# A change to a kernel

A Trainium2 kernel in Tile for eight cores. Each change is traced through the code before it is run; then its result is given, and at the end why.

## The inputs

From the reference program:

~~~python
kernel_name = 'mk_flamingo_gated_d1_seqx_r4_1268f4'
~~~

The reference program's inputs, by name, type and shape, before any split over the cores:

~~~text
x: bfloat16 [32, 112, 256]
ctx_1024: bfloat16 [32, 375, 256]
g_xattn: bfloat16 [1]
g_ffn: bfloat16 [1]
L0_xattn_ln_m_g: bfloat16 [256]
L0_xattn_ln_m_b: bfloat16 [256]
L0_xattn_ln_l_g: bfloat16 [256]
L0_xattn_ln_l_b: bfloat16 [256]
L0_xattn_Wq: bfloat16 [256, 1024]
L0_xattn_Wkv: bfloat16 [256, 2048]
L0_xattn_Wout: bfloat16 [1024, 256]
L0_ffn_gate_w: bfloat16 [256, 8]
L0_ffn_w1: bfloat16 [8, 256, 1024]
L0_ffn_b1: bfloat16 [8, 1024]
L0_ffn_w2: bfloat16 [8, 1024, 256]
L0_ffn_b2: bfloat16 [8, 256]
~~~

## The kernel

This version passes the check below.

~~~python
import math
from contextlib import ExitStack
import concourse.bass as bass
import concourse.tile as tile
from concourse import mybir
F32 = mybir.dt.float32
BF = mybir.dt.bfloat16
U32 = mybir.dt.uint32
I32 = mybir.dt.int32
ALU = mybir.AluOpType
ACT = mybir.ActivationFunctionType
AX = mybir.AxisListType
PSUM = bass.MemoryType.PSUM
NB, LQ, LC, D = 4, 112, 375, 256
H, DH, INNER = 16, 64, 1024
E, F = 8, 1024
EPS = 1e-5
W = 2 * LQ
CORES = ("core_a", "core_b", "hbm")
def input_shard_spec():
    return {"x": (CORES, None, None), "ctx_1024": (CORES, None, None)}
def kernel(tc, ins, outs):
    nc = tc.nc
    x, ctx = ins["x"], ins["ctx_1024"]
    wq, wkv, wout = ins["L0_xattn_Wq"], ins["L0_xattn_Wkv"], ins["L0_xattn_Wout"]
    gate_w, w1, b1, w2, b2 = (ins["L0_ffn_" + k] for k in ("gate_w", "w1", "b1", "w2", "b2"))
    out = outs[0]
    with tc.sbuf_pool(name="const", bufs=1) as cp, ExitStack() as stack, \
            tc.tile_pool(name="psum", bufs=2, space=PSUM) as pp:
        mp = stack.enter_context(tc.sbuf_pool(name="moe", bufs=1))
        wp = stack.enter_context(tc.sbuf_pool(name="work", bufs=2))
        att = ExitStack()
        ap = att.enter_context(tc.sbuf_pool(name="att", bufs=1))
        ctx_sb = [cp.tile([125, 3, D], BF, name=f"ctx{b}") for b in range(NB)]
        x_sb = cp.tile([LQ, NB, D], BF, name="x_sb")
        wkv_sb = cp.tile([128, 2, 2 * INNER], BF, name="wkv_sb")
        wq_sb = cp.tile([128, 2, INNER], BF, name="wq_sb")
        wout_sb = cp.tile([128, 8, D], BF, name="wout_sb")
        lnv = cp.tile([128, 8], BF, name="lnv")
        gg = cp.tile([128, 2], BF, name="gg")
        w1_sb = [cp.tile([128, 2, F], BF, name=f"w1_{e}") for e in range(E)]
        w2_sb = [cp.tile([128, 8, D], BF, name=f"w2_{e}") for e in range(E)]
        gate_sb = cp.tile([128, 2, E], BF, name="gate_sb")
        b1_sb = cp.tile([128, F], BF, name="b1_sb")
        b2_sb = cp.tile([128, D], BF, name="b2_sb")
        ident = cp.tile([128, 128], BF, name="ident")
        nc.gpsimd.memset(ident[:], 1.0)
        nc.gpsimd.affine_select(out=ident[:], in_=ident[:], compare_op=ALU.is_equal, fill=0.0,
                                base=0, pattern=[[-1, 128]], channel_multiplier=1)
        mhalf = cp.tile([128, 4], F32, name="mhalf")
        nc.gpsimd.memset(mhalf[:], -0.5)
        wkv_v = wkv[:, :].rearrange("(k p) n -> p k n", p=128)
        nc.sync.dma_start(out=ctx_sb[0][:], in_=ctx[0].rearrange("(c p) d -> p c d", p=125))
        nc.scalar.dma_start(out=x_sb[:], in_=x[:, :, :].rearrange("b p d -> p b d"))
        for i, (q, n) in enumerate(((nc.sync, "ln_m_g"), (nc.scalar, "ln_m_b"), (nc.gpsimd, "ln_l_g"),
                                    (nc.gpsimd, "ln_l_b"))):
            q.dma_start(out=lnv[:, 2 * i:2 * i + 2],
                        in_=ins["L0_xattn_" + n][:].rearrange("(k p) -> p k", p=128))
        nc.sync.dma_start(out=wkv_sb[:, :, INNER:], in_=wkv_v[:, :, INNER:])
        nc.scalar.dma_start(out=wq_sb[:], in_=wq[:, :].rearrange("(k p) n -> p k n", p=128))
        for b in range(1, NB):
            if b == 2:
                nc.sync.dma_start(out=wkv_sb[:, :, 0:INNER], in_=wkv_v[:, :, 0:INNER])
            nc.sync.dma_start(out=ctx_sb[b][:], in_=ctx[b].rearrange("(c p) d -> p c d", p=125))
        nc.gpsimd.dma_start(out=gg[:, 0:1], in_=ins["g_xattn"][:].partition_broadcast(128))
        nc.gpsimd.dma_start(out=gg[:, 1:2], in_=ins["g_ffn"][:].partition_broadcast(128))
        nc.sync.dma_start(out=wout_sb[:], in_=wout[:, :].rearrange("(k p) n -> p k n", p=128))
        nc.gpsimd.dma_start(out=gate_sb[:], in_=gate_w[:, :].rearrange("(k p) e -> p k e", p=128))
        for e in range(E):
            nc.sync.dma_start(out=w1_sb[e][:], in_=w1[e].rearrange("(k p) n -> p k n", p=128))
            nc.sync.dma_start(out=w2_sb[e][:], in_=w2[e].rearrange("(k p) n -> p k n", p=128))
        lng = cp.tile([128, 8], F32, name="lng")
        mone = cp.tile([128, 1], F32, name="mone")
        iota8 = cp.tile([128, E], F32, name="iota8")
        tg = cp.tile([128, 2], F32, name="tg")
        iotaW = cp.tile([128, W], BF, name="iotaW")
        iotaF = cp.tile([128, 2 * W], BF, name="iotaF")
        ones = cp.tile([LQ, 128], BF, name="ones")
        upper = cp.tile([LQ, LQ], BF, name="upper")
        sel = cp.tile([128, E, W], BF, name="sel")
        euler = cp.tile([128, 1], F32, name="euler")
        warm = cp.tile([128, 1], F32, name="warm")
        nc.scalar.activation(out=warm[:], in_=mhalf[:, 0:1], func=ACT.Exp)
        x1 = cp.tile([LQ, NB, D], F32, name="x1")
        hi = cp.tile([128, NB, D], BF, name="hi")
        grs = [cp.tile([128, E], F32, name=f"gr{b}") for b in range(NB)]
        ixf = cp.tile([LQ, NB, 2], F32, name="ixf")
        wv = cp.tile([LQ, NB, 2], F32, name="wv")
        mem = cp.tile([LQ, NB, 2, E], BF, name="mem")
        rec = cp.tile([128, NB * H], F32, name="rec")
        KT = [ap.tile([128, 8, 504], BF, name=f"KT{i}") for i in range(2)] * 2
        QT = [ap.tile([128, 8, LQ], BF, name=f"QT{i}") for i in range(2)] * 2
        V = [ap.tile([125, 4, H, DH + 1], BF, name=f"V{i}") for i in range(2)] * 2
        for i in range(2):
            nc.gpsimd.memset(KT[i][:, :, 487:504], 0.0)
            nc.gpsimd.memset(V[i][:, :, :, DH:DH + 1], 1.0)
        KS = [(0, 125), (125, 125), (250, 125), (375, 112)]
        def layer_stats(mv, src, j):
            st = wp.tile([128, 6], F32, name="bnst", bufs=4)
            p = src.shape[0]
            nc.vector.bn_stats(out=st[0:p, :], in_=src)
            nc.vector.bn_aggr(out=mv[0:p, j, :], in_=st[0:p, :])
        xnTs = {}
        xmv = cp.tile([LQ, NB, 2], F32, name="xmv")
        xrs = cp.tile([LQ, NB], F32, name="xrs")
        def latent_stats(lo, hi_):
            for b in range(max(lo, 2) if lo else 0, hi_):
                layer_stats(xmv, x_sb[:, b, :], b)
            nc.vector.tensor_scalar(out=xrs[:, lo:hi_], in0=xmv[:, lo:hi_, 1], scalar1=1.0 + EPS,
                                    scalar2=EPS * EPS, op0=ALU.mult, op1=ALU.add)
            nc.gpsimd.tensor_tensor(out=xrs[:, lo:hi_], in0=xrs[:, lo:hi_], in1=mhalf[0:LQ, 0:hi_ - lo], op=ALU.pow)
        def norm(b):
            mv = wp.tile([128, 3, 2], F32, name="mv")
            for c in range(3):
                layer_stats(mv, ctx_sb[b][:, c, :], c)
                yield
            rs = wp.tile([128, 3], F32, name="rs")
            nc.vector.tensor_scalar(out=rs[0:125, :], in0=mv[0:125, :, 1], scalar1=EPS, scalar2=None, op0=ALU.add)
            nc.gpsimd.tensor_tensor(out=rs[0:125, :], in0=rs[0:125, :], in1=mhalf[0:125, 0:3], op=ALU.pow)
            if b == 0:
                latent_stats(0, 1)
                layer_stats(xmv, x_sb[:, 1, :], 1)
            yield
            xn = ap.tile([125, 4, D], BF, name="xn")
            for c in range(4):
                p = KS[c][1]
                src = ctx_sb[b][:, c, :] if c < 3 else x_sb[:, b, :]
                m, r = (mv[0:p, c, 0:1], rs[0:p, c:c + 1]) if c < 3 else (xmv[:, b, 0:1], xrs[:, b:b + 1])
                eng = nc.vector if b < 2 else nc.gpsimd
                eng.tensor_scalar(out=xn[0:p, c, :], in0=src, scalar1=m, scalar2=r, op0=ALU.subtract, op1=ALU.mult)
            if b == 0:
                nc.vector.tensor_copy(out=lng[:], in_=lnv[:])
                latent_stats(1, NB)
            yield
            xnT = xnTs[b] = ap.tile([128, 2, 487], BF, name=f"xnT{b % 2}")
            for k in range(2):
                pt = pp.tile([128, 4, 128], BF, name="mm", bufs=3)
                for c in range(4):
                    p = KS[c][1]
                    nc.tensor.transpose(pt[:, c, 0:p], xn[0:p, c, k * 128:(k + 1) * 128], ident[0:p, 0:p])
                for o, i_, m in ((xnT[:, k, 0:LC].rearrange("p (c n) -> p c n", c=3), pt[:, 0:3, 0:125], 0),
                                 (xnT[:, k, LC:487], pt[:, 3, 0:LQ], 4)):
                    if k:
                        nc.vector.tensor_scalar(out=o, in0=i_, scalar1=lng[:, m + 1:m + 2],
                                                scalar2=lng[:, m + 3:m + 4], op0=ALU.mult, op1=ALU.add)
                    else:
                        nc.scalar.activation(out=o, in_=i_, func=ACT.Identity, scale=lng[:, m:m + 1],
                                             bias=lng[:, m + 2:m + 3])
            yield
        def proj_q(b, g):
            pq = pp.tile([128, 4, LQ], F32, name="mm", bufs=3)
            for j in range(4):
                i = 4 * g + j
                for k in range(2):
                    nc.tensor.matmul(pq[:, j, :], lhsT=wq_sb[:, k, i * 128:(i + 1) * 128], rhs=xnTs[b][:, k, LC:487],
                                     start=k == 0, stop=k == 1)
            nc.vector.tensor_copy(out=QT[b][:, 4 * g:4 * g + 4, :], in_=pq[:])
        def proj_k(b, i):
            pk = pp.tile([128, 512], F32, name="mm", bufs=3)
            for k in range(2):
                nc.tensor.matmul(pk[:, 0:487], lhsT=wkv_sb[:, k, i * 128:(i + 1) * 128], rhs=xnTs[b][:, k, :],
                                 start=k == 0, stop=k == 1)
            nc.vector.tensor_copy(out=KT[b][:, i, 0:487], in_=pk[:, 0:487])
        def proj_v(b, u):
            c, n = u // 2, u % 2
            s, p = KS[c]
            pv = pp.tile([128, 512], F32, name="mm", bufs=3)
            for k in range(2):
                nc.tensor.matmul(pv[0:p, :], lhsT=xnTs[b][:, k, s:s + p],
                                 rhs=wkv_sb[:, k, INNER + n * 512:INNER + (n + 1) * 512],
                                 start=k == 0, stop=k == 1)
            src = pv[0:p, :].rearrange("p (h d) -> p h d", d=DH)
            if b == 0 and u % 2:
                nc.vector.tensor_copy(out=V[b][0:p, c, n * 8:(n + 1) * 8, 0:DH], in_=src)
            else:
                nc.scalar.copy(out=V[b][0:p, c, n * 8:(n + 1) * 8, 0:DH], in_=src)
        def project(b):
            for i in range(8):
                if i % 4 == 0:
                    proj_q(b, i // 4)
                proj_k(b, i)
                proj_v(b, i)
                yield
        PT = [ap.tile([128, 2 * 448 + 16], BF, name=f"PT{i}") for i in range(3)]
        for t in PT:
            nc.gpsimd.memset(t[:, 896:], 0.0)
        osbs, pos = {}, {}
        def scores(b, i):
            psc = pp.tile([128, 2, 512], F32, name="s")
            for c in range(4):
                s, p = KS[c]
                for hh in range(2):
                    r = slice(hh * 64, hh * 64 + 64)
                    nc.tensor.matmul(psc[:, hh, c * LQ:(c + 1) * LQ], lhsT=KT[b][r, i, s:s + 128],
                                     rhs=QT[b][r, i, :], start=True, stop=True)
            nc.scalar.activation(out=PT[i % 3][:, 0:896].rearrange("p (h n) -> p h n", h=2), in_=psc[:, :, 0:448],
                                 func=ACT.Exp, scale=DH ** -0.5)
        def values(b, i):
            if i == 0:
                osbs[b] = wp.tile([LQ, H, DH], BF, name="osb")
            if i % 2 == 0:
                pos[b] = pp.tile([128, 4, DH + 1], F32, name="o", bufs=1)
            po, g = pos[b], i // 2
            for hh in range(2):
                h = 2 * i + hh
                for c in range(4):
                    p = KS[c][1]
                    o = hh * 448 + c * LQ
                    nc.tensor.matmul(po[:, h % 4, :], lhsT=PT[i % 3][0:p, o:o + 128], rhs=V[b][0:p, c, h, :],
                                     start=c == 0, stop=c == 3)
            if i % 2 == 1:
                rc = rec[0:LQ, b * H + 4 * g:b * H + 4 * g + 4]
                nc.vector.reciprocal(out=rc, in_=po[0:LQ, :, DH])
                nc.vector.tensor_tensor(out=osbs[b][:, 4 * g:4 * g + 4, :], in0=po[0:LQ, :, 0:DH],
                                        in1=rc.unsqueeze(2).to_broadcast([LQ, 4, DH]), op=ALU.mult)
        def after(b):
            pt = pp.tile([128, 8, LQ], BF, name="mm", bufs=3)
            of = osbs[b][:].rearrange("p h d -> p (h d)")
            for i in range(8):
                nc.tensor.transpose(pt[:, i, :], of[:, i * 128:(i + 1) * 128], ident[0:LQ, 0:LQ])
            oT = wp.tile([128, 8, LQ], BF, name="oT", bufs=1)
            nc.vector.tensor_copy(out=oT[:], in_=pt[:])
            yield
            pa = pp.tile([128, D], F32, name="mm", bufs=3)
            for i in range(8):
                nc.tensor.matmul(pa[0:LQ, :], lhsT=oT[:, i, :], rhs=wout_sb[:, i, :], start=i == 0, stop=i == 7)
            nc.vector.scalar_tensor_tensor(out=x1[:, b, :], in0=pa[0:LQ, :], scalar=tg[0:LQ, 0:1], in1=x_sb[:, b, :],
                                           op0=ALU.mult, op1=ALU.add)
            mv = wp.tile([128, 1, 2], F32, name="mv2")
            layer_stats(mv, x1[:, b, :], 0)
            rs = wp.tile([128, 1], F32, name="rs2")
            nc.gpsimd.tensor_scalar(out=rs[0:LQ, :], in0=mv[0:LQ, :, 1], scalar1=1.0, scalar2=EPS,
                                    op0=ALU.mult, op1=ALU.add)
            nc.gpsimd.tensor_tensor(out=rs[0:LQ, :], in0=rs[0:LQ, :], in1=mhalf[0:LQ, 0:1], op=ALU.pow)
            yield
            xf = wp.tile([LQ, D], F32, name="xf", bufs=1)
            nc.vector.tensor_scalar(out=xf[:], in0=x1[:, b, :], scalar1=mv[0:LQ, 0, 0:1], scalar2=rs[0:LQ, :],
                                    op0=ALU.subtract, op1=ALU.mult)
            lo = wp.tile([LQ, D], BF, name="lo", bufs=1)
            nc.vector.tensor_copy(out=hi[0:LQ, b, :], in_=xf[:])
            nc.vector.tensor_tensor(out=lo[:], in0=xf[:], in1=hi[0:LQ, b, :], op=ALU.subtract)
            yield
            pt = pp.tile([128, 2, 2, LQ], BF, name="mm", bufs=3)
            for j, src in enumerate((hi[0:LQ, b, :], lo[:])):
                for k in range(2):
                    nc.tensor.transpose(pt[:, j, k, :], src[:, k * 128:(k + 1) * 128], ident[0:LQ, 0:LQ])
            xT = wp.tile([128, 2, 2, LQ], BF, name="xT", bufs=1)
            nc.vector.tensor_copy(out=xT[:], in_=pt[:])
            yield
            pl = pp.tile([128, E], F32, name="mm", bufs=3)
            for n in range(4):
                nc.tensor.matmul(pl[0:LQ, :], lhsT=xT[:, n // 2, n % 2, :], rhs=gate_sb[:, n % 2, :],
                                 start=n == 0, stop=n == 3)
            lg = wp.tile([LQ, E], F32, name="lg")
            nc.vector.tensor_copy(out=lg[:], in_=pl[0:LQ, :])
            mx = wp.tile([LQ, 8], F32, name="mx")
            ix = wp.tile([LQ, 8], U32, name="ix")
            nc.vector.max(out=mx[:], in_=lg[:])
            nc.vector.max_index(out=ix[:], in_max=mx[:], in_values=lg[:])
            nc.vector.tensor_copy(out=ixf[:, b, :], in_=ix[:, 0:2])
            w0, w1_ = wv[:, b, 0:1], wv[:, b, 1:2]
            nc.gpsimd.tensor_tensor(out=w1_, in0=mx[:, 1:2], in1=mx[:, 0:1], op=ALU.subtract)
            nc.gpsimd.tensor_tensor(out=w1_, in0=euler[0:LQ, :], in1=w1_, op=ALU.pow)
            nc.gpsimd.tensor_scalar(out=w0, in0=w1_, scalar1=1.0, scalar2=None, op0=ALU.add)
            nc.gpsimd.tensor_tensor(out=w0, in0=w0, in1=mone[0:LQ, :], op=ALU.pow)
            nc.gpsimd.tensor_tensor(out=w1_, in0=w1_, in1=w0, op=ALU.mult)
            yield
            t = wp.tile([LQ, 2, E], BF, name="t8")
            nc.vector.tensor_scalar(out=t[:, 0, :], in0=iota8[0:LQ, :], scalar1=ixf[:, b, 0:1], scalar2=None,
                                    op0=ALU.is_equal)
            nc.vector.tensor_scalar(out=t[:, 1, :], in0=iota8[0:LQ, :], scalar1=ixf[:, b, 0:1],
                                    scalar2=-2.0 if b % 2 else 0.0, op0=ALU.is_gt, op1=ALU.add)
            nc.vector.scalar_tensor_tensor(out=mem[:, b, 0, :], in0=iota8[0:LQ, :], scalar=ixf[:, b, 1:2],
                                           in1=t[:, 0, :], op0=ALU.is_equal, op1=ALU.add)
            nc.vector.scalar_tensor_tensor(out=mem[:, b, 1, :], in0=iota8[0:LQ, :], scalar=ixf[:, b, 1:2],
                                           in1=t[:, 1, :], op0=ALU.is_gt, op1=ALU.add)
            yield
        yrs = [mp.tile([128, 2, 256], BF, name=f"yr{i}") for i in range(2)]
        shapes, starts = {}, {}
        xgs = [mp.tile([128, E, 2, 256], BF, name=f"xg{g}") for g in range(2)]
        CTs = [mp.tile([LQ, 2, 4, LQ], BF, name=f"CT{g}") for g in range(2)]
        css = [mp.tile([1, 2, E], I32, name=f"cs{g}") for g in range(2)]
        G = mp.tile([128, 2, E, W], BF, name="G")
        PE, SC, VE = nc.tensor, nc.scalar, nc.vector
        ENG = mybir.EngineType
        def onehots(b):
            r = b % 2
            pr = pp.tile([128, E], F32, name="mm", bufs=3)
            nc.tensor.matmul(pr[0:LQ, :], lhsT=upper[:], rhs=mem[:, b, 0, :], start=True, stop=not r)
            if r:
                nc.tensor.matmul(pr[0:LQ, :], lhsT=ones[:, 0:LQ], rhs=mem[:, b - 1, 0, :], start=False, stop=True)
                pc = pp.tile([128, 2, E], F32, name="mm", bufs=3)
                nc.tensor.matmul(pc[:], lhsT=ones[:], rhs=mem[:, b - 1, :, :], start=True, stop=False)
                nc.tensor.matmul(pc[:], lhsT=ones[:], rhs=mem[:, b, :, :], start=False, stop=True)
            nc.vector.scalar_tensor_tensor(out=grs[b][0:LQ, :], in0=pr[0:LQ, :], scalar=1.0, in1=mem[:, b, 0, :],
                                           op0=ALU.add, op1=ALU.mult)
            if r:
                cs = css[b // 2]
                nc.vector.tensor_scalar(out=cs[:, 0, :], in0=pc[0:1, 0, :], scalar1=1.0, scalar2=float(W),
                                        op0=ALU.max, op1=ALU.min)
                nc.vector.tensor_scalar(out=cs[:, 1, :], in0=pc[0:1, 1, :], scalar1=float(W), scalar2=float(2 * W),
                                        op0=ALU.add, op1=ALU.min)
                if b == 1:
                    registers(0)
            for e in range(E):
                nc.vector.tensor_scalar(out=G[:, r, e, :], in0=iotaW[:], scalar1=grs[b][:, e:e + 1],
                                        scalar2=None, op0=ALU.is_equal)
                if e % 4 == 3:
                    yield
        def registers(g):
            cs = css[g]
            _, vals = nc.values_load_multi_w_load_instructions(
                cs[0:1, 0, :], engines=[ENG.PE, ENG.Activation, ENG.DVE], min_val=1, max_val=W,
                skip_runtime_bounds_check_because="clamped on the vector engine")
            _, starts[g] = nc.values_load_multi_w_load_instructions(
                cs[0:1, 1, :], engines=[ENG.DVE], min_val=0, max_val=2 * W,
                skip_runtime_bounds_check_because="clamped on the vector engine")
            sh = []
            for q, dims in ((PE, []), (SC, [(256, 4)]), (VE, [(256, 2)])):
                regs = [q.shape_register(8 * g + e) for e in range(E)]
                for e in range(0, E, 4):
                    q.move_shape(regs[e:e + 4], [[(1, v)] + dims for v in vals[e:e + 4]])
                sh.append(regs)
            shapes[g] = list(zip(*sh))
        def gather(g, e):
            xg, sh = xgs[g], shapes[g]
            px = pp.tile([128, 2, 256], F32, name="mm", bufs=3)
            for k in range(2):
                for r in range(2):
                    nc.tensor.matmul(px[:, k, 0:W].shape_from_register(sh[e][0]),
                                     lhsT=hi[:, 2 * g + r, k * 128:(k + 1) * 128],
                                     rhs=G[:, r, e, :].shape_from_register(sh[e][0]), start=r == 0, stop=r == 1)
            nc.vector.tensor_copy(out=xg[:, e, :, 0:W].shape_from_register(sh[e][2]),
                                  in_=px[:, :, 0:W].shape_from_register(sh[e][2]))
        def gathers(g):
            for e in range(E):
                gather(g, e)
                if e % 4 == 3:
                    yield
        def placement(g):
            b0, b1_ = 2 * g, 2 * g + 1
            pr = pp.tile([128, 2, E], F32, name="mm", bufs=3)
            for r, b in enumerate((b0, b1_)):
                nc.tensor.matmul(pr[0:LQ, r, :], lhsT=upper[:], rhs=mem[:, b, 0, :], start=True, stop=False)
                if r:
                    nc.tensor.matmul(pr[0:LQ, r, :], lhsT=ones[:, 0:LQ], rhs=mem[:, b0, 0, :], start=False, stop=False)
                nc.tensor.matmul(pr[0:LQ, r, :], lhsT=ones[:, 0:LQ], rhs=mem[:, b0, 1, :], start=False, stop=False)
                nc.tensor.matmul(pr[0:LQ, r, :], lhsT=ones[:, 0:LQ], rhs=mem[:, b1_, 1, :], start=False, stop=True)
            pos = mp.tile([LQ, 2, 2], F32, name="pos")
            junk = mp.tile([LQ, E], F32, name="junk")
            for r, b in enumerate((b0, b1_)):
                for j in range(2):
                    nc.vector.scalar_tensor_tensor(out=junk[:], in0=iota8[0:LQ, :], scalar=ixf[:, b, j:j + 1],
                                                   in1=pr[0:LQ, r, :], op0=ALU.is_equal, op1=ALU.mult,
                                                   accum_out=pos[:, r, j:j + 1])
            yield
            CT = CTs[g]
            for r, b in enumerate((b0, b1_)):
                ga = mp.tile([LQ, 2, 2 * W], BF, name="ga")
                for j in range(2):
                    nc.vector.tensor_scalar(out=ga[:, j, :], in0=iotaF[0:LQ, :], scalar1=pos[:, r, j:j + 1],
                                            scalar2=wv[:, b, j:j + 1], op0=ALU.is_equal, op1=ALU.mult)
                gw = mp.tile([LQ, 2 * W], BF, name="gw")
                nc.vector.tensor_tensor(out=gw[:], in0=ga[:, 0, :], in1=ga[:, 1, :], op=ALU.add)
                yield
                pc = pp.tile([128, 4, LQ], BF, name="mm", bufs=3)
                for c in range(4):
                    nc.tensor.transpose(pc[0:LQ, c, :], gw[:, c * LQ:(c + 1) * LQ], ident[0:LQ, 0:LQ])
                nc.scalar.copy(out=CT[:, r, :, :], in_=pc[0:LQ, :, :])
        def both(*gs):
            live = list(gs)
            while live:
                for g in list(live):
                    if next(g, g) is g:
                        live.remove(g)
                    else:
                        yield
        def tail(b):
            yield from after(b)
            yield from onehots(b)
        def constants():
            nc.gpsimd.memset(mone[:], -1.0)
            nc.gpsimd.iota(iota8[:], pattern=[[1, E]], base=0, channel_multiplier=0,
                           allow_small_or_imprecise_dtypes=True)
            nc.gpsimd.iota(iotaW[:], pattern=[[1, W]], base=1, channel_multiplier=0, allow_small_or_imprecise_dtypes=True)
            nc.gpsimd.iota(iotaF[:], pattern=[[1, 2 * W]], base=-W, channel_multiplier=0,
                           allow_small_or_imprecise_dtypes=True)
            nc.gpsimd.memset(ones[:], 1.0)
            nc.gpsimd.memset(upper[:], 1.0)
            nc.gpsimd.affine_select(out=upper[:], in_=upper[:], compare_op=ALU.is_gt, fill=0.0,
                                    base=0, pattern=[[1, LQ]], channel_multiplier=-1)
            nc.gpsimd.memset(sel[:], 1.0)
            nc.gpsimd.affine_select(out=sel[:], in_=sel[:], compare_op=ALU.is_equal, fill=0.0,
                                    base=0, pattern=[[-1, E], [0, W]], channel_multiplier=1)
            nc.gpsimd.memset(euler[:], math.e)
            for t in grs + [hi, b1_sb, b2_sb] + yrs:
                nc.gpsimd.memset(t[:], 0.0)
            nc.gpsimd.dma_start(out=b1_sb[0:E, :], in_=b1[:, :])
            nc.gpsimd.dma_start(out=b2_sb[0:E, :], in_=b2[:, :])
        def step(g):
            if g is not None:
                next(g, None)
        def drain(g):
            if g is not None:
                for _ in g:
                    pass
        if True:
            with tc.manual_schedule(engines={ENG.PE, ENG.Activation, ENG.DVE, ENG.Pool}):
                drain(norm(0))
                nc.scalar.activation(out=tg[:], in_=gg[:], func=ACT.Tanh)
                nrm = norm(1)
                for i in range(8):
                    proj_v(0, i)
                    if i in (2, 4):
                        proj_q(0, i // 2 - 1)
                    if i == 7:
                        proj_k(0, 0)
                    if i in (1, 2, 3, 4, 6):
                        step(nrm)
            drain(nrm)
            constants()
            later = []
            for b in range(NB):
                prj = project(b + 1) if b + 1 < NB else None
                nrm = norm(b + 2) if b + 2 < NB else None
                for i in range(8):
                    scores(b, i)
                    if b == 0 and i < 7:
                        proj_k(0, i + 1)
                    step(prj)
                    if i:
                        values(b, i - 1)
                    elif b:
                        values(b - 1, 7)
                        if b == 3:
                            later += [both(after(2), gathers(0))]
                        else:
                            later.append(tail(b - 1))
                    step(nrm)
                    for _ in range(2 if b == 3 else 1):
                        while later and next(later[0], later) is later:
                            later.pop(0)
                drain(nrm)
            values(NB - 1, 7)
            check = mp.tile([LQ, NB * H], F32, name="check")
            good = mp.tile([LQ, 2], F32, name="good")
            nc.vector.tensor_scalar(out=check[:], in0=rec[0:LQ, :], scalar1=1e20, scalar2=None, op0=ALU.is_le)
            nc.vector.scalar_tensor_tensor(out=check[:], in0=rec[0:LQ, :], scalar=1e-15, in1=check[:],
                                           op0=ALU.is_ge, op1=ALU.mult, accum_out=good[:, 0:1])
            for t in later:
                drain(t)
        att.close()
        rp = stack.enter_context(tc.sbuf_pool(name="recv", bufs=1, reuse_waits="tile"))
        mine = [rp.tile([LQ, 2 * D + 2 * g], BF, name=f"mine{g}") for g in range(2)]
        every = [rp.tile([LQ, 8, 2 * D + 2 * g], BF, name=f"every{g}") for g in range(2)]
        def ffn1(g, e):
            sh = shapes[g][e]
            hT = mp.tile([128, 8, 256], BF, name="hT", bufs=2)
            for q in range(2):
                ph = pp.tile([128, 4, 256], F32, name="s")
                for i in range(4):
                    f = 4 * q + i
                    fs = slice(f * 128, (f + 1) * 128)
                    o = ph[:, i, 0:W].shape_from_register(sh[0])
                    for k in range(2):
                        nc.tensor.matmul(o, lhsT=w1_sb[e][:, k, fs],
                                         rhs=xgs[g][:, e, k, 0:W].shape_from_register(sh[0]), start=k == 0, stop=False)
                    nc.tensor.matmul(o, lhsT=b1_sb[:, fs], rhs=sel[:, e, :].shape_from_register(sh[0]),
                                     start=False, stop=True)
                nc.scalar.activation(out=hT[:, 4 * q:4 * q + 4, 0:W].shape_from_register(sh[1]),
                                     in_=ph[:, :, 0:W].shape_from_register(sh[1]), func=ACT.Gelu)
            return hT
        def ffn2(g, e, hT, yT):
            sh = shapes[g][e]
            py = pp.tile([128, 2, 256], F32, name="mm", bufs=3)
            for d in range(2):
                ds_ = slice(d * 128, (d + 1) * 128)
                o = py[:, d, 0:W].shape_from_register(sh[0])
                for f in range(8):
                    nc.tensor.matmul(o, lhsT=w2_sb[e][:, f, ds_], rhs=hT[:, f, 0:W].shape_from_register(sh[0]),
                                     start=f == 0, stop=False)
                nc.tensor.matmul(o, lhsT=b2_sb[:, ds_], rhs=sel[:, e, :].shape_from_register(sh[0]),
                                 start=False, stop=True)
            yr = yrs[e % 2]
            nc.vector.tensor_copy(out=yr[:, :, 0:W].shape_from_register(sh[2]),
                                  in_=py[:, :, 0:W].shape_from_register(sh[2]))
            nc.vector.tensor_copy(out=yT[:, :, bass.ds(starts[g][e], W)], in_=yr[:, :, 0:W])
        def combine(g, yT):
            ys = mp.tile([LQ, 4, D], BF, name="ys")
            for h in range(2):
                pt = pp.tile([128, 2, 2, 128], BF, name="mm", bufs=3)
                for c in range(2):
                    for d in range(2):
                        s = (2 * h + c) * LQ
                        nc.tensor.transpose(pt[0:LQ, c, d, :], yT[:, d, s:s + LQ], ident[:])
                (nc.scalar.copy if h else nc.vector.tensor_copy)(
                    out=ys[:, 2 * h:2 * h + 2, :], in_=pt[0:LQ].rearrange("p c d n -> p c (d n)"))
            yield
            for r in range(2):
                b = 2 * g + r
                po = pp.tile([128, D], F32, name="mm", bufs=3)
                for c in range(4):
                    nc.tensor.matmul(po[0:LQ, :], lhsT=CTs[g][:, r, c, :], rhs=ys[:, c, :], start=c == 0, stop=c == 3)
                nc.vector.scalar_tensor_tensor(out=mine[g][:, r * D:(r + 1) * D], in0=po[0:LQ, :], scalar=tg[0:LQ, 1:2],
                                               in1=x1[:, b, :], op0=ALU.mult, op1=ALU.add)
        def exact(b, fp):
            drain(norm(b))
            for g in range(2):
                proj_q(b, g)
            for i in range(8):
                proj_k(b, i)
                proj_v(b, i)
            o = osbs[b] = fp.tile([LQ, H, DH], BF, name="osbx")
            for h in range(H):
                i, r = h // 2, slice((h % 2) * 64, (h % 2) * 64 + 64)
                psc = pp.tile([128, 2, 512], F32, name="s")
                nc.tensor.matmul(psc[0:LQ, 0, 0:487], lhsT=QT[b][r, i, :], rhs=KT[b][r, i, 0:487], start=True, stop=True)
                m = fp.tile([LQ, 3], F32, name="m")
                nc.vector.tensor_reduce(out=m[:, 0:1], in_=psc[0:LQ, 0, 0:487], axis=AX.X, op=ALU.max)
                nc.vector.tensor_scalar(out=m[:, 0:1], in0=m[:, 0:1], scalar1=-DH ** -0.5, scalar2=None, op0=ALU.mult)
                p_ = fp.tile([LQ, 487], BF, name="p")
                nc.scalar.activation(out=p_[:], in_=psc[0:LQ, 0, 0:487], func=ACT.Exp, scale=DH ** -0.5,
                                     bias=m[:, 0:1], accum_out=m[:, 1:2])
                nc.vector.reciprocal(out=m[:, 2:3], in_=m[:, 1:2])
                pt = pp.tile([128, 4, LQ], BF, name="mm", bufs=3)
                ptx = fp.tile([128, 4, LQ], BF, name="ptx")
                for c, (s, n) in enumerate(KS):
                    nc.tensor.transpose(pt[0:n, c, :], p_[:, s:s + n], ident[0:LQ, 0:LQ])
                    nc.vector.tensor_copy(out=ptx[0:n, c, :], in_=pt[0:n, c, :])
                po = pp.tile([128, DH], F32, name="mm", bufs=3)
                for c, (s, n) in enumerate(KS):
                    nc.tensor.matmul(po[0:LQ, :], lhsT=ptx[0:n, c, :], rhs=V[b][0:n, c, h, 0:DH],
                                     start=c == 0, stop=c == 3)
                nc.vector.tensor_scalar(out=o[:, h, :], in0=po[0:LQ, :], scalar1=m[:, 2:3], scalar2=None, op0=ALU.mult)
            drain(after(b))
            drain(onehots(b))
        def store(g):
            for k, q in enumerate((nc.sync, nc.sync)):
                q.dma_start(out=out[:, :, :].rearrange("(r b) p d -> b p r d", r=8)[2 * g + k],
                            in_=every[g][:, :, k * D:(k + 1) * D])
        with tc.collective(replica_groups=[list(range(8))], shared_outs=[every[0][:], every[1][:]], sems=2) as cc:
            with tc.manual_schedule(engines={ENG.PE, ENG.Activation, ENG.DVE, ENG.Pool}):
                yTs = [mp.tile([128, 2, 3 * W], BF, name=f"yT{g}") for g in range(2)]
                hs = {}
                a3, o2, o3, p0, p1 = after(3), onehots(2), onehots(3), placement(0), placement(1)
                nc.vector.memset(mine[1][:, 2 * D + 1:], 0.0)
                nc.vector.tensor_copy(out=mine[1][:, 2 * D:2 * D + 1], in_=good[:, 0:1])
                side = {0: [a3], 1: [a3], 2: [o2], 3: [a3, o2], 4: [a3, p0], 5: [a3, a3, p0], 6: [o3], 7: [p0]}
                for e in range(E):
                    hs[e] = ffn1(0, e)
                    if e:
                        ffn2(0, e - 1, hs[e - 1], yTs[0])
                    for g in side[e]:
                        step(g)
                ffn2(0, 7, hs[7], yTs[0])
                drain(o3)
                drain(p0)
                registers(1)
                gather(1, 0)
                gather(1, 1)
                cb = combine(0, yTs[0])
                for e in range(E):
                    hs[e] = ffn1(1, e)
                    if e + 2 < E:
                        gather(1, e + 2)
                    if e in (0, 1):
                        step(cb)
                    if e == 1:
                        drain(cb)
                        cc.remote_dma_broadcast_einops(every[0][:], mine[0][:], remote_sem=cc.sems[0],
                                                       repeat="R p f -> S p R f")
                        cc.wait_inc(cc.sems[0], 16, acquire=[every[0][:]])
                        store(0)
                    if e:
                        ffn2(1, e - 1, hs[e - 1], yTs[1])
                    if e in (1, 2, 4, 6):
                        step(p1)
                ffn2(1, 7, hs[7], yTs[1])
                drain(p1)
                drain(combine(1, yTs[1]))
                cc.remote_dma_broadcast_einops(every[1][:], mine[1][:], remote_sem=cc.sems[1],
                                               repeat="R p f -> S p R f")
                cc.wait_inc(cc.sems[1], 16, acquire=[every[1][:]])
                store(1)
        ok = mp.tile([LQ, 8], F32, name="ok")
        okb = mp.tile([LQ, 1], BF, name="okb")
        bad = mp.tile([1, 1], I32, name="bad")
        nc.vector.tensor_scalar(out=ok[:], in0=every[1][:, :, 2 * D], scalar1=float(NB * H), scalar2=None,
                                op0=ALU.is_equal)
        nc.vector.tensor_reduce(out=good[:, 1:2], in_=ok[:], axis=AX.X, op=ALU.min)
        nc.vector.tensor_copy(out=okb[:], in_=good[:, 1:2])
        pf = pp.tile([128, 1], F32, name="mm", bufs=3)
        nc.tensor.matmul(pf[:], lhsT=ones[:], rhs=okb[:], start=True, stop=True)
        nc.vector.tensor_scalar(out=bad[:], in0=pf[0:1, :], scalar1=-1.0, scalar2=float(LQ), op0=ALU.mult, op1=ALU.add)
        flag = nc.values_load(bad[0:1, 0:1], min_val=0, max_val=LQ,
                              engines=[ENG.PE, ENG.Activation, ENG.DVE, ENG.Pool, ENG.SP],
                              skip_runtime_bounds_check_because="a count of at most 112")
        with tc.If(flag > 0, preferred_fallthrough_block=False):
            with tc.sbuf_pool(name="exact", bufs=1) as ap:
                KT = [ap.tile([128, 8, 504], BF, name="KTx")] * NB
                QT = [ap.tile([128, 8, LQ], BF, name="QTx")] * NB
                V = [ap.tile([125, 4, H, DH + 1], BF, name="Vx")] * NB
                for g in range(2):
                    exact(2 * g, ap)
                    exact(2 * g + 1, ap)
                    if g:
                        registers(1)
                    drain(gathers(g))
                    drain(placement(g))
                    for e in range(E):
                        ffn2(g, e, ffn1(g, e), yTs[g])
                    drain(combine(g, yTs[g]))
                with tc.collective(replica_groups=[list(range(8))], shared_outs=[every[0][:], every[1][:]],
                                   sems=2) as cc:
                    for g in range(2):
                        cc.remote_dma_broadcast_einops(every[g][:], mine[g][:], remote_sem=cc.sems[g],
                                                       repeat="R p f -> S p R f")
                    for g in range(2):
                        cc.wait_inc(cc.sems[g], 16, acquire=[every[g][:]])
                for g in range(2):
                    store(g)
        stack.close()
~~~

## The check

Each version is built for the chip and then run in the instruction-level simulator with its race detector on. The run must end, and the outputs must be finite and agree with the reference within bounds. A version can fail by a data race, a semaphore race, a deadlock, NaN or inf, wrong values, a read of memory that it has not written, or a refusal by the build. The simulator fills memory that was never written with NaN and refuses most reads of bytes that still belong to an earlier tile. Tile gives a tile its slot at its first write; tiles of one tag take their slots in the order in which the code first writes them, while other ready work may be reordered; a deadlock over slots is found when the kernel is built. The race detector takes semaphore waits and drains, with what follows from them, as order. Queue order serves between TensorE's matmuls and transposes, except in the row-tile case below; on another engine it does not order a compute instruction's write after an earlier compute instruction's read, whatever the distance. It also counts as data races, when nothing orders them, two engines on one PSUM bank and 32-partition quadrant, reads included; two matmuls from different row tiles of one tiling mode into one bank and quadrant; and two Pool instructions in which different Q7 cores both read or both write the same 16 partitions, the cores being counted from each operand's start partition. A wait on an engine's compute instruction covers its earlier compute instructions. Most reads of SBUF or PSUM bytes last written under another tensor's name are refused, padding included.

## Change 1, to the kernel above

~~~diff
--- before.py
+++ after.py
@@ -16,6 +16,7 @@
 E, F = 8, 1024
 EPS = 1e-5
 W = 2 * LQ
+SHIFT = 60.0
 CORES = ("core_a", "core_b", "hbm")
 def input_shard_spec():
     return {"x": (CORES, None, None), "ctx_1024": (CORES, None, None)}
@@ -41,14 +42,16 @@
         w1_sb = [cp.tile([128, 2, F], BF, name=f"w1_{e}") for e in range(E)]
         w2_sb = [cp.tile([128, 8, D], BF, name=f"w2_{e}") for e in range(E)]
         gate_sb = cp.tile([128, 2, E], BF, name="gate_sb")
-        b1_sb = cp.tile([128, F], BF, name="b1_sb")
-        b2_sb = cp.tile([128, D], BF, name="b2_sb")
+        b1_sb = cp.tile([E, F], BF, name="b1_sb")
+        b1T = cp.tile([128, 8, E], F32, name="b1T")
         ident = cp.tile([128, 128], BF, name="ident")
         nc.gpsimd.memset(ident[:], 1.0)
         nc.gpsimd.affine_select(out=ident[:], in_=ident[:], compare_op=ALU.is_equal, fill=0.0,
                                 base=0, pattern=[[-1, 128]], channel_multiplier=1)
         mhalf = cp.tile([128, 4], F32, name="mhalf")
+        shift = cp.tile([128, 1], F32, name="shift")
         nc.gpsimd.memset(mhalf[:], -0.5)
+        nc.gpsimd.memset(shift[:], -SHIFT)
         wkv_v = wkv[:, :].rearrange("(k p) n -> p k n", p=128)
         nc.sync.dma_start(out=ctx_sb[0][:], in_=ctx[0].rearrange("(c p) d -> p c d", p=125))
         nc.scalar.dma_start(out=x_sb[:], in_=x[:, :, :].rearrange("b p d -> p b d"))
@@ -77,7 +80,6 @@
         iotaF = cp.tile([128, 2 * W], BF, name="iotaF")
         ones = cp.tile([LQ, 128], BF, name="ones")
         upper = cp.tile([LQ, LQ], BF, name="upper")
-        sel = cp.tile([128, E, W], BF, name="sel")
         euler = cp.tile([128, 1], F32, name="euler")
         warm = cp.tile([128, 1], F32, name="warm")
         nc.scalar.activation(out=warm[:], in_=mhalf[:, 0:1], func=ACT.Exp)
@@ -194,7 +196,7 @@
                     nc.tensor.matmul(psc[:, hh, c * LQ:(c + 1) * LQ], lhsT=KT[b][r, i, s:s + 128],
                                      rhs=QT[b][r, i, :], start=True, stop=True)
             nc.scalar.activation(out=PT[i % 3][:, 0:896].rearrange("p (h n) -> p h n", h=2), in_=psc[:, :, 0:448],
-                                 func=ACT.Exp, scale=DH ** -0.5)
+                                 func=ACT.Exp, scale=DH ** -0.5, bias=shift[:])
         def values(b, i):
             if i == 0:
                 osbs[b] = wp.tile([LQ, H, DH], BF, name="osb")
@@ -264,6 +266,11 @@
             nc.gpsimd.tensor_scalar(out=w0, in0=w1_, scalar1=1.0, scalar2=None, op0=ALU.add)
             nc.gpsimd.tensor_tensor(out=w0, in0=w0, in1=mone[0:LQ, :], op=ALU.pow)
             nc.gpsimd.tensor_tensor(out=w1_, in0=w1_, in1=w0, op=ALU.mult)
+            gx = wp.tile([LQ, 2, E], BF, name="gx")
+            for j in range(2):
+                nc.gpsimd.tensor_scalar(out=gx[:, j, :], in0=iota8[0:LQ, :], scalar1=ixf[:, b, j:j + 1],
+                                        scalar2=wv[:, b, j:j + 1], op0=ALU.is_equal, op1=ALU.mult)
+            nc.gpsimd.tensor_tensor(out=gws[b][:, 2 * W:], in0=gx[:, 0, :], in1=gx[:, 1, :], op=ALU.add)
             yield
             t = wp.tile([LQ, 2, E], BF, name="t8")
             nc.vector.tensor_scalar(out=t[:, 0, :], in0=iota8[0:LQ, :], scalar1=ixf[:, b, 0:1], scalar2=None,
@@ -278,7 +285,9 @@
         yrs = [mp.tile([128, 2, 256], BF, name=f"yr{i}") for i in range(2)]
         shapes, starts = {}, {}
         xgs = [mp.tile([128, E, 2, 256], BF, name=f"xg{g}") for g in range(2)]
-        CTs = [mp.tile([LQ, 2, 4, LQ], BF, name=f"CT{g}") for g in range(2)]
+        CTs = [mp.tile([LQ + E, 2, 4, LQ], BF, name=f"CT{g}") for g in range(2)]
+        gws = [mp.tile([LQ, 2 * W + E], BF, name=f"gw{b}") for b in range(NB)]
+        yss = [mp.tile([LQ + E, 4, D], BF, name=f"ys{g}") for g in range(2)]
         css = [mp.tile([1, 2, E], I32, name=f"cs{g}") for g in range(2)]
         G = mp.tile([128, 2, E, W], BF, name="G")
         PE, SC, VE = nc.tensor, nc.scalar, nc.vector
@@ -316,7 +325,7 @@
                 cs[0:1, 1, :], engines=[ENG.DVE], min_val=0, max_val=2 * W,
                 skip_runtime_bounds_check_because="clamped on the vector engine")
             sh = []
-            for q, dims in ((PE, []), (SC, [(256, 4)]), (VE, [(256, 2)])):
+            for q, dims in ((PE, []), (SC, []), (VE, [(256, 2)])):
                 regs = [q.shape_register(8 * g + e) for e in range(E)]
                 for e in range(0, E, 4):
                     q.move_shape(regs[e:e + 4], [[(1, v)] + dims for v in vals[e:e + 4]])
@@ -332,6 +341,11 @@
                                      rhs=G[:, r, e, :].shape_from_register(sh[e][0]), start=r == 0, stop=r == 1)
             nc.vector.tensor_copy(out=xg[:, e, :, 0:W].shape_from_register(sh[e][2]),
                                   in_=px[:, :, 0:W].shape_from_register(sh[e][2]))
+        def hidden_bias():
+            pb = pp.tile([128, 8, E], BF, name="mm", bufs=3)
+            for f in range(8):
+                nc.tensor.transpose(pb[:, f, :], b1_sb[:, f * 128:(f + 1) * 128], ident[0:E, 0:E])
+            nc.vector.tensor_copy(out=b1T[:], in_=pb[:])
         def gathers(g):
             for e in range(E):
                 gather(g, e)
@@ -360,13 +374,13 @@
                 for j in range(2):
                     nc.vector.tensor_scalar(out=ga[:, j, :], in0=iotaF[0:LQ, :], scalar1=pos[:, r, j:j + 1],
                                             scalar2=wv[:, b, j:j + 1], op0=ALU.is_equal, op1=ALU.mult)
-                gw = mp.tile([LQ, 2 * W], BF, name="gw")
-                nc.vector.tensor_tensor(out=gw[:], in0=ga[:, 0, :], in1=ga[:, 1, :], op=ALU.add)
+                gw = gws[b]
+                nc.vector.tensor_tensor(out=gw[:, 0:2 * W], in0=ga[:, 0, :], in1=ga[:, 1, :], op=ALU.add)
                 yield
                 pc = pp.tile([128, 4, LQ], BF, name="mm", bufs=3)
                 for c in range(4):
-                    nc.tensor.transpose(pc[0:LQ, c, :], gw[:, c * LQ:(c + 1) * LQ], ident[0:LQ, 0:LQ])
-                nc.scalar.copy(out=CT[:, r, :, :], in_=pc[0:LQ, :, :])
+                    nc.tensor.transpose(pc[0:LQ + E, c, :], gw[:, c * LQ:(c + 1) * LQ + E], ident[0:LQ, 0:LQ])
+                nc.scalar.copy(out=CT[:, r, :, :], in_=pc[0:LQ + E, :, :])
         def both(*gs):
             live = list(gs)
             while live:
@@ -389,14 +403,12 @@
             nc.gpsimd.memset(upper[:], 1.0)
             nc.gpsimd.affine_select(out=upper[:], in_=upper[:], compare_op=ALU.is_gt, fill=0.0,
                                     base=0, pattern=[[1, LQ]], channel_multiplier=-1)
-            nc.gpsimd.memset(sel[:], 1.0)
-            nc.gpsimd.affine_select(out=sel[:], in_=sel[:], compare_op=ALU.is_equal, fill=0.0,
-                                    base=0, pattern=[[-1, E], [0, W]], channel_multiplier=1)
             nc.gpsimd.memset(euler[:], math.e)
-            for t in grs + [hi, b1_sb, b2_sb] + yrs:
+            for t in grs + [hi] + yrs:
                 nc.gpsimd.memset(t[:], 0.0)
-            nc.gpsimd.dma_start(out=b1_sb[0:E, :], in_=b1[:, :])
-            nc.gpsimd.dma_start(out=b2_sb[0:E, :], in_=b2[:, :])
+            nc.gpsimd.dma_start(out=b1_sb[:], in_=b1[:, :])
+            for t in yss:
+                nc.gpsimd.dma_start(out=t[LQ:LQ + E, 3, :], in_=b2[:, :])
         def step(g):
             if g is not None:
                 next(g, None)
@@ -442,10 +454,11 @@
                             later.pop(0)
                 drain(nrm)
             values(NB - 1, 7)
+            hidden_bias()
             check = mp.tile([LQ, NB * H], F32, name="check")
             good = mp.tile([LQ, 2], F32, name="good")
-            nc.vector.tensor_scalar(out=check[:], in0=rec[0:LQ, :], scalar1=1e20, scalar2=None, op0=ALU.is_le)
-            nc.vector.scalar_tensor_tensor(out=check[:], in0=rec[0:LQ, :], scalar=1e-15, in1=check[:],
+            nc.vector.tensor_scalar(out=check[:], in0=rec[0:LQ, :], scalar1=1e30, scalar2=None, op0=ALU.is_le)
+            nc.vector.scalar_tensor_tensor(out=check[:], in0=rec[0:LQ, :], scalar=1e-30, in1=check[:],
                                            op0=ALU.is_ge, op1=ALU.mult, accum_out=good[:, 0:1])
             for t in later:
                 drain(t)
@@ -464,11 +477,10 @@
                     o = ph[:, i, 0:W].shape_from_register(sh[0])
                     for k in range(2):
                         nc.tensor.matmul(o, lhsT=w1_sb[e][:, k, fs],
-                                         rhs=xgs[g][:, e, k, 0:W].shape_from_register(sh[0]), start=k == 0, stop=False)
-                    nc.tensor.matmul(o, lhsT=b1_sb[:, fs], rhs=sel[:, e, :].shape_from_register(sh[0]),
-                                     start=False, stop=True)
-                nc.scalar.activation(out=hT[:, 4 * q:4 * q + 4, 0:W].shape_from_register(sh[1]),
-                                     in_=ph[:, :, 0:W].shape_from_register(sh[1]), func=ACT.Gelu)
+                                         rhs=xgs[g][:, e, k, 0:W].shape_from_register(sh[0]), start=k == 0, stop=k == 1)
+                    nc.scalar.activation(out=hT[:, f, 0:W].shape_from_register(sh[1]),
+                                         in_=ph[:, i, 0:W].shape_from_register(sh[1]), func=ACT.Gelu,
+                                         bias=b1T[:, f, e:e + 1])
             return hT
         def ffn2(g, e, hT, yT):
             sh = shapes[g][e]
@@ -478,15 +490,13 @@
                 o = py[:, d, 0:W].shape_from_register(sh[0])
                 for f in range(8):
                     nc.tensor.matmul(o, lhsT=w2_sb[e][:, f, ds_], rhs=hT[:, f, 0:W].shape_from_register(sh[0]),
-                                     start=f == 0, stop=False)
-                nc.tensor.matmul(o, lhsT=b2_sb[:, ds_], rhs=sel[:, e, :].shape_from_register(sh[0]),
-                                 start=False, stop=True)
+                                     start=f == 0, stop=f == 7)
             yr = yrs[e % 2]
             nc.vector.tensor_copy(out=yr[:, :, 0:W].shape_from_register(sh[2]),
                                   in_=py[:, :, 0:W].shape_from_register(sh[2]))
             nc.vector.tensor_copy(out=yT[:, :, bass.ds(starts[g][e], W)], in_=yr[:, :, 0:W])
         def combine(g, yT):
-            ys = mp.tile([LQ, 4, D], BF, name="ys")
+            ys = yss[g]
             for h in range(2):
                 pt = pp.tile([128, 2, 2, 128], BF, name="mm", bufs=3)
                 for c in range(2):
@@ -494,13 +504,15 @@
                         s = (2 * h + c) * LQ
                         nc.tensor.transpose(pt[0:LQ, c, d, :], yT[:, d, s:s + LQ], ident[:])
                 (nc.scalar.copy if h else nc.vector.tensor_copy)(
-                    out=ys[:, 2 * h:2 * h + 2, :], in_=pt[0:LQ].rearrange("p c d n -> p c (d n)"))
+                    out=ys[0:LQ, 2 * h:2 * h + 2, :], in_=pt[0:LQ].rearrange("p c d n -> p c (d n)"))
             yield
             for r in range(2):
                 b = 2 * g + r
                 po = pp.tile([128, D], F32, name="mm", bufs=3)
                 for c in range(4):
-                    nc.tensor.matmul(po[0:LQ, :], lhsT=CTs[g][:, r, c, :], rhs=ys[:, c, :], start=c == 0, stop=c == 3)
+                    n = LQ + E * (c == 3)
+                    nc.tensor.matmul(po[0:LQ, :], lhsT=CTs[g][0:n, r, c, :], rhs=ys[0:n, c, :],
+                                     start=c == 0, stop=c == 3)
                 nc.vector.scalar_tensor_tensor(out=mine[g][:, r * D:(r + 1) * D], in0=po[0:LQ, :], scalar=tg[0:LQ, 1:2],
                                                in1=x1[:, b, :], op0=ALU.mult, op1=ALU.add)
         def exact(b, fp):
~~~

### Trace

1. The diff, hunk by hunk.
- `SHIFT = 60.0`: new constant.
- `b1_sb` shrinks from 128 rows to `[E, F]`; `b2_sb` goes; `b1T` `[128, 8, E]` F32 and `shift` `[128, 1]` are added, with a Pool memset of `shift`.
- `sel` goes.
- `scores`: `bias=shift[:]` on the Exp.
- `after`: `gx` (work pool) and three Pool instructions ending in `gws[b][:, 2 * W:]`.
- moe pool: `CTs` gets 120 rows; `gws` (4 tiles) and `yss` (2) replace `gw` and `ys`.
- `registers`: the ACT shape becomes `[(1, v)]`.
- `hidden_bias`: one `mm` tile, eight transposes, one DVE copy; called after `values(NB - 1, 7)`.
- `placement`: transposes of 120 columns.
- `constants`: memsets of `sel`, `b1_sb`, `b2_sb` go; b2 is loaded into `yss` rows 112-119.
- check bounds become 1e30 and 1e-30.
- `ffn1`: eight Gelu instructions with a bias; bias matmuls go. `ffn2`: bias matmuls go.
- `combine`: K = 120 for `c == 3`.

2. Shift in the softmax. `shift` is memset on all 128 partitions by Pool before ACT reads it, and Tile orders that pair. A zero score gives exp(-60), about 8.8e-27, which bf16 holds. The row sum of 487 such values is about 4.3e-24, so `rec` is about 2.3e23, inside 1e-30 to 1e30. Numerator and the column `DH` of `po` carry the same factor, which cancels. The old bound 1e20 would have failed; it was raised in the same diff. Closed.

3. Does the count still reach 64? `check` is 1 per entry when both bounds hold, summed by `accum_out=good[:, 0:1]` over NB*H = 64 columns, and `ok` compares with 64. Typical rows keep the fallback untaken; a row outside the bounds goes to `exact`, which uses its own max, not `shift`. Closed.

4. Hidden bias. `b1_sb[:, f * 128:(f + 1) * 128]` is `[8, 128]`; with `ident[0:E, 0:E]` it gives `pb[:, f, :]` `[128, 8]`. f = 0 lands at byte 0, f = 4 at 64, f = 7 at 112, in one bank. The Trainium skill states that a 2-byte transpose writes pairs as 4-byte words and is right for unit-step, even, 4-byte-aligned runs; 8 elements at multiples of 16 bytes meet that. All eight start on partition 0, so no two row tiles meet in the bank. The DVE copy then reads 64 written columns and fills `b1T` completely. `b1T[p, f, e]` = b1[e, f*128 + p], which is the index used in `ffn1`. The DMA fills all 8 rows of `b1_sb`, so the dropped memset is not missed.

5. Can `pb` close a cycle over the three `mm` slots? Each earlier `mm` tile in `after`, `onehots`, `project` and `gather` is read before its generator yields or the function returns, so each release depends only on earlier code. `pb` waits only for the b1 load, issued in `constants`. No cycle.

6. `ffn1` banks. `ph` is `[128, 4, 256]` F32: i = 0, 1 in its first bank, i = 2, 3 in its second. Now ACT reads `ph[:, 0, 0:W]` while PE is about to write `ph[:, 1, 0:W]` in the same bank. Is that a collision? The two accesses belong to one tile, and Tile serializes two engines on the same bank of one tensor even at different bytes. So the matmuls of i = 1 wait for the Gelu of i = 0, and that Gelu waits only for earlier matmuls. i = 1's `start` clears bits of the bank, not data, and group 0 has already been completed. i = 2 starts a fresh bank; i = 3 waits for i = 2's Gelu. The cost is time. Closed by the same-bank ordering.

7. Shape registers. ACT operands are now `hT[:, f, 0:W]` and `ph[:, i, 0:W]`, one free dimension of step 1, matching `[(1, v)]` as PE's registers already do. There is no leftover ACT use of the old `(256, 4)` dimension: `sh[1]` occurs only here. `hT` is written for v columns in each f and read by `ffn2` for the same v. Groups still have `start` at the first and `stop` at the last: k = 1 in `ffn1`, f = 7 in `ffn2`. The bias operand `b1T[:, f, e:e + 1]` is `[128, 1]` F32, as an ACTIVATE takes.

8. Output bias. `gx[:, j, :]` is w_j where the expert index equals e; the sum lands in columns 448-455 of `gws[b]`. Both pointer scalars are F32, all operands are SBUF and start at partition 0, so every Q7 core keeps its own rows. `ixf` comes from DVE earlier in the same step, `wv` from the Pool lines directly above; Tile orders both. No PSUM operand reaches Pool.

9. The transposes in `placement`. c = 0 takes columns 0-119, c = 2 takes 224-343, c = 3 takes 336-455, which ends exactly at 2W + E = 456. DVE writes 0-447 and Pool 448-455, so each column has a writer. Order of calls: `placement(0)` follows `after(0)` and `after(1)`; for group 1, a3 is stepped at e = 0, 1, 3, 4 and twice at 5, six steps for six yields, before p1 begins in the second loop. Output is `pc[0:120, c, :]`, 112 columns, even and aligned. The ACT copy reads precisely those rows into a 120-row `CT`.

10. `combine`. For c = 0..2, n = 112; for c = 3, n = 112 + 8 = 120. `yss[g][112:120, 3, :]` is the b2 DMA's `[8, 256]`; rows 0-111 are copied by DVE (h = 0) and ACT (h = 1). Rows 112-119 of slots 0-2 are never written but never read. CT row 112 + e of slot 3 holds token t's weight for expert e, so the added product is sum of w_j b2[e_j], the same term that came through `yT` before. K = 112 and K = 120 both use the full row tile.

11. Names and the fallback. `gws` and `yss` are bound before `after` or `constants` runs. No use of `sel`, `b2_sb`, `ys = mp.tile` or the old `gw` remains. In the `exact` branch `gws`, `CTs` and rows 0-111 of `yss` are rewritten, while b2 rows and `b1T` persist in pools that stay open.

12. Space, per partition, padded to 32 bytes. const: 101,632 (weights w1 and w2 65,536; wkv 8,192; ctx 6,144; x1, wq, wout 4,096 each; the rest 9,472). moe: yr 2,048, xg 16,384, CT 3,584, gw 3,712, ys 4,096, cs 128, G 7,168, ga 1,792, hT 8,192, yT 5,376, small 448, total 52,928. work: 9,024. att: KT 16,128, QT 3,584, V 16,640, xn 2,048, xnT 3,904, PT 5,472, total 47,776. Sum 211,360 against about 212,800: about 1,400 bytes left. The change adds 1,120 net. Later, recv 18,496 plus exact 28,096 is 46,592, below att's 47,776. Check of const's rest: x_sb 2,048, b1_sb 2,048, hi 2,048, iotas 1,344, b1T, ident, ones, rec 1,024, upper 224, and smalls 736, total 9,472. It agrees. The Trainium skill gives the limit as about 208 KiB, so this is tight but fits.

13. Weighing. No fault was found in order, coverage or values. The riskiest new access is the per-i Gelu read of `ph` beside PE's next write in the same bank, closed by Tile's same-bank serialization within a tensor. The remaining doubts are the margin of about 1,400 bytes and the builder's acceptance of the Pool `is_equal`/`mult` form with two pointers. The forecast is that the version passes.

Verdict before the run: it passes the check (chance of passing: 85 in 100).

### Result

The version passed the check.

## Why change 1 passed

A near version produced NaN or inf:

~~~text
concourse.bass_interp.WorkerFailure: Worker process crashed during simulation: 1 (exit code 1), 2 (exit code 1), 3 (exit code 1), 4 (exit code 1), 5 (exit code 1), 6 (exit code 1), 7 (exit code 1), 8 (exit code 1)
Worker 1 raised bass_rust.NonfiniteError: dt.float32@s_388_set:[[1024, 128], [512, 2], [1, 448]]_acted has 52717 nonfinite elements, 45.965576171875%
(The other workers' errors are in this exception's `raised`, and on stderr.)
~~~

From that version to this one (the hunks that bear on the fault; 14 others are left out):

~~~diff
--- before.py
+++ after.py
@@ -17,4 +17,5 @@
 EPS = 1e-5
 W = 2 * LQ
+SHIFT = 60.0
 CORES = ("core_a", "core_b", "hbm")
 def input_shard_spec():
@@ -49,5 +50,7 @@
                                 base=0, pattern=[[-1, 128]], channel_multiplier=1)
         mhalf = cp.tile([128, 4], F32, name="mhalf")
+        shift = cp.tile([128, 1], F32, name="shift")
         nc.gpsimd.memset(mhalf[:], -0.5)
+        nc.gpsimd.memset(shift[:], -SHIFT)
         wkv_v = wkv[:, :].rearrange("(k p) n -> p k n", p=128)
         nc.sync.dma_start(out=ctx_sb[0][:], in_=ctx[0].rearrange("(c p) d -> p c d", p=125))
@@ -195,5 +197,5 @@
                                      rhs=QT[b][r, i, :], start=True, stop=True)
             nc.scalar.activation(out=PT[i % 3][:, 0:896].rearrange("p (h n) -> p h n", h=2), in_=psc[:, :, 0:448],
-                                 func=ACT.Exp, scale=200.0)
+                                 func=ACT.Exp, scale=DH ** -0.5, bias=shift[:])
         def values(b, i):
             if i == 0:
~~~

The Exp in `scores` is the place where the near version breaks. It passes because its argument stays below the fp32 limit near 88.7 on these inputs: `func=ACT.Exp, scale=DH ** -0.5, bias=shift[:]` computes exp(s/8 - 60), which overflows only for a raw score s above about 1190. The constant factor cancels between the `po` columns and the column `DH` that `rec` inverts. The bounds 1e-30 and 1e30 admit the enlarged reciprocals.

The near version has `scale=200.0` and no bias, so s above about 0.444 overflows. Its message names an access `[[1024, 128], [512, 2], [1, 448]]`, the pattern of `psc[:, :, 0:448]`. That is 128 × 2 × 448 = 114,688 elements, of which 52,717 (45.97 %) are nonfinite, fitting scores spread around zero. The other lines of that diff play no part in that message.

The deciding rule is that the checker stops on a nonfinite result of an activation such as this Exp, seen in the message; that NaN or inf can fail a version is stated by the check; the instruction's formula is the skill page's. `exact` cannot rescue such a run in the simulator, since the error comes before `flag` is read. The scale suffices to explain the contrast; correct scale without the shift in this version is not run.

On a chip. No chip run of this version is shown, and a pass in the simulator leaves that open.

The trace in hindsight. Step 2 decided it but tested only a zero score; the overflow end, where the near version broke, was never computed. Step 3: "a row outside the bounds goes to `exact`" is too wide, since in the simulator a nonfinite Exp ends the run first, and a flag that is raised sends every row there. Step 5: "`pb` waits only for the b1 load" is false; it also needs `ident` and a free `mm` slot. Step 6: "that Gelu waits only for earlier matmuls" is false; it also needs `b1T`, the ACT shape register and an `hT` slot (`bufs=2`). Neither closes a cycle. Step 12's sums recount: 211,360 bytes, about 1,400 left, net growth 1,120, later pools 46,592. The pass settles step 13's doubts for the checker: the space margin and the Pool `is_equal`/`mult` form.

To carry over. When a softmax without a row maximum changes its Exp scale or bias, compute the raw score at which the exponent overflows and the one at which the row sum underflows, and match the reciprocal bounds to both.
